# A change to a kernel

A Trainium2 kernel in raw Bass. Each change is traced through the code before it is run; then its result is given, and at the end why.

## The inputs

From the reference program:

~~~python
kernel_name = 'mk_perceiver_d1_seqx_r4_670a15'
~~~

The reference program's inputs, by name, type and shape:

~~~text
x: float32 [4, 256, 256]
ctx_1024: float32 [4, 4096, 256]
L0_xattn_w1_w: float32 [256, 256]
L0_xattn_w1_b: float32 [256]
L0_xattn_w2_w: float32 [256, 512]
L0_xattn_w2_b: float32 [256]
L0_attn_q_w: float32 [256, 256]
L0_attn_q_b: float32 [256]
L0_attn_k_w: float32 [256, 256]
L0_attn_k_b: float32 [256]
L0_attn_v_w: float32 [256, 256]
L0_attn_v_b: float32 [256]
L0_attn_o_w: float32 [256, 256]
L0_attn_o_b: float32 [256]
L0_ffn_gate_w: float32 [8, 256]
L0_ffn_wg: float32 [8, 1024, 256]
L0_ffn_wu: float32 [8, 1024, 256]
L0_ffn_wd: float32 [8, 256, 1024]
~~~

## The kernel

This version passes the check below. Parts that the changes do not touch are left out, as marked.

~~~python
import concourse.bass as bass
from concourse import mybir
from contextlib import ExitStack
F32 = mybir.dt.float32
F32R = mybir.dt.float32r
I32 = mybir.dt.int32
BF16 = mybir.dt.bfloat16
ALU = mybir.AluOpType
ACT = mybir.ActivationFunctionType
X_AXIS = mybir.AxisListType.X
P = 128
BATCH, NTOK, D = 4, 256, 256
KEYS = 4096
TOK = BATCH * NTOK
TILES = TOK // P
TPB = NTOK // P
DUOS = TILES // 2
DC = D // P
KT = KEYS // P
BANK = 512
TPG = BANK // P
CHUNKS = KEYS // BANK
PIECES = KEYS // BANK
PAIR = 2
PAIRS = KT // PAIR
HEADS, DH, WIN = 16, 16, 64
HPC = P // DH
KEY0 = [0, P - WIN]
STRIPS = 3
UNITS = [(t, hc) for t in range(2) for hc in range(DC)]
QUAD = 32
QUADS = P // QUAD
SIDES = 2
GROUPS = SIDES
WORK = [(b, u) for b in range(BATCH) for u in range(len(UNITS))]
LOOK = 3
GROUP0 = [GROUPS * n for n in range(len(WORK) + 1)]
E, INNER, TOPK = 8, 1024, 2
# ... lines 39 to 45 left out
PLACES = 4
SPARE = P
PICKS = TOPK * TILES
# ... lines 49 to 55 stand in the diff
ROWS_BANK = [7, 7, 1, 2, 3]
ROWS_HEADS = [len(UNITS), 2 * len(UNITS), 3 * len(UNITS), len(WORK) - 2, len(WORK)]
BLOCKS = TILES + 1
WARM_ROUTED = [1, 1, 6, 4, 2, 1]
RING = 3
UPS = 3
# ... lines 62 to 66 left out
NORM_SECOND = 5
RAW, SPLIT, VALS = 6, 3, 6
# ... lines 69 to 77 stand in the diff
LOWEST = -3.0e38
MASKED = -1.0e30
FIRST = 1
def perceiver(nc, x, ctx, ctx_cols, first_weights, w2_b, second_weights, third_weights, o_b, up_weights, down_weights, out):
    stack = ExitStack()
    with stack:
        def sb(name, cols, dt=F32):
            return stack.enter_context(nc.sbuf_tensor(name, [P, cols], dt))
        def sem(name):
            return stack.enter_context(nc.semaphore(name))
# ... lines 88 to 109 left out
        v_wide = v_wide_f.rearrange("p (t h n) -> p t h n", t=BATCH * STRIPS, h=HEADS)
# ... lines 111 to 116 left out
        x3n = x3n_f.rearrange("p (t d) -> p t d", t=TILES)
        place_row = place_row_f.bitcast(BF16).rearrange("p (i r) -> p i r", i=PICKS)
        xrT = xrT_f.rearrange("p (c n) -> p c n", c=DC)
# ... lines 120 to 123 left out
        _, last_tokens, same = cut(region_w, [RAW * DC * BANK - 2 * P, P, P])
        before_last = sb("tokens_before_last", 1)
        xr_t = sb("residual", TILES * D)
        xr = xr_t[:, :].rearrange("p (t d) -> p t d", t=TILES)
# ... lines 128 to 132 left out
            return [stack.enter_context(nc.sbuf_tensor(f"{name}_{part}", [P, cols], F32R)) for part in ("high", "low")]
# ... lines 134 to 137 left out
        late_rows = sb("late_rows", TPB * D)[:, :].rearrange("p (t d) -> p t d", t=TPB)
# ... lines 139 to 141 left out
        w_hi, w_lo = [t[:, 0:RING * DC * BANK].rearrange("p (r c n) -> p r c n", r=RING, c=DC) for t in wide_parts]
# ... lines 143 to 145 left out
        qwT, kwT, vwT, owT, gwT, qbc, kbc, vbc = cut(third_sb, [DC * D] * 4 + [DC * E] + [DC] * 3)
        qwT, kwT, vwT, owT, gwT = [part.rearrange("p (c n) -> p c n", c=DC) for part in (qwT, kwT, vwT, owT, gwT)]
        gate = sb("centred_gate", DC * E)[:, :].rearrange("p (c e) -> p c e", c=DC)
        even_share, gate_mean = sb("even_share", P), sb("gate_mean", E)
        ident = sb("ident", P)
        zeros = sb("zeros", D + 1)[:, :]
        row_numbers, row_number = sb("row_numbers", P, BF16)[:, :], sb("row_number", 1)
        spare_row, minus_spare, spare_i = sb("spare_row", 1), sb("minus_spare", 1), sb("spare_rows", 1, I32)
        tile_of_token = sb("tile_of_token", PICKS * PAIR, BF16)[:, :].rearrange("p (i a) -> p i a", a=PAIR)
        each_tile = sb("each_tile", EVEN, BF16)[:, :]
# ... lines 156 to 162 stand in the diff
        earlier, ones = sb("earlier", P, BF16), sb("ones", P, BF16)
        b2r = sb("b2_rows", D)
        obr = sb("ob_rows", D)
        eps_c, minus_half = sb("eps", 1), sb("minus_half", 1)
        bn = sb("ln_stats", TILES * 6)[:, :].rearrange("p (t s) -> p t s", t=TILES)
        mv = sb("ln_mean_var", TILES * 2)[:, :].rearrange("p (t s) -> p t s", t=TILES)
        sd, shift = sb("ln_sd", TILES), sb("ln_shift", TILES)
        rstd = sb("ln_rstd", TILES)
# ... lines 171 to 178 left out
        x2nT = xnT
# ... lines 180 to 182 left out
        act_pause, pool_pause = sb("act_pause", 5), sb("pool_pause", PAIRS)
        less_top = sb("logits_below_top", TILES * E)[:, :].rearrange("p (t e) -> p t e", t=TILES)
        level = sb("level_with_top", TILES * E)[:, :].rearrange("p (t e) -> p t e", t=TILES)
        nth = sb("choices", TOPK * BLOCKS * E, BF16)[:, :].rearrange("p (n t e) -> p n t e", n=TOPK, t=BLOCKS)
        top = [sb(f"top{n}", TILES) for n in range(TOPK)]
        winner = [sb(f"winner{n}", TILES) for n in range(TOPK)]
        behind, gsum = sb("behind", TILES), sb("gate_sum", TILES)
        lower_i = sb("lower_i", E * (E + 1))[:, :].rearrange("p (e f) -> p e f", e=E)
# ... lines 191 to 197 stand in the diff
        prob_parts = sb("prob_parts", PARTS * PICKS * PAIR, BF16)[:, :].rearrange("p (v i a) -> p v i a", v=PARTS, a=PAIR)
        place_tile = place_tile_f.bitcast(BF16).rearrange("p (i v j) -> p i v j", i=PICKS, v=PARTS)
# ... lines 200 to 209 left out
        bank = [psum[:, n * BANK:(n + 1) * BANK] for n in range(8)]
        mean_sum = bank[6][:, BANK - E:BANK]
        consts = sem("consts")
        pool_step = sem("pool_step")
# ... lines 214 to 220 left out
        var_ready, sd_ready, xn_ready = sem("var_ready"), sem("sd_ready"), sem("xn_ready")
# ... lines 222 to 232 left out
        proj_done, proj_out = sem("proj_done"), sem("proj_out")
        shifting, bias2_ready = sem("shifting"), sem("bias2_ready")
        rstd_ready, x2_turned, x2T_ready, biased = sem("rstd_ready"), sem("x2_turned"), sem("x2T_ready"), sem("biased")
        zeroed = sem("zeroed")
        masks_ready, sides_ready = sem("masks_ready"), sem("sides_ready")
        local_done, row_max, less_max, local_exp = sem("local_done"), sem("row_max"), sem("less_max"), sem("local_exp")
        halved = sem("halved")
# ... lines 240 to 245 stand in the diff
        behind_ready, gate_exp = sem("behind_ready"), sem("gate_exp_done")
        picks_ready, ranks_done = sem("picks_ready"), sem("ranks_done")
        x3_ready, bias3_ready = [sem(f"x3_ready{s}") for s in range(len(LAST_ROWS))], sem("bias3_ready")
# ... lines 249 to 253 left out
        up_loaded = [sem(f"up_loaded{n}") for n in range(UPS)]
# ... lines 255 to 257 left out
        high_ready, low_ready = sem("high_ready"), sem("low_ready")
# ... lines 259 to 277 left out
        def values_of(b, a, strips):
            return v_wide[:, b * STRIPS:(b + 1) * STRIPS][:, strips, a::SIDES, a * DH:(a + 1) * DH]
        def values_from(part, a):
            return part.rearrange("p (t h d) -> p t h d", h=HEADS, d=DH)[:, :, a::SIDES, :]
        def group_of(k):
            j, g = divmod(k, 2 * DC)
            return w_up[j % UPS].rearrange("p (g c n) -> p g c n", g=2 * DC, c=DC)[:, g]
# ... lines 285 to 308 left out
        def _(sp):
# ... lines 310 to 356 left out
            def load_up(j):
                n = j % UPS
                rows = expert_of(up_weights, j)
                if j >= UPS:
                    sp.wait_ge(low_ready, (j - UPS + 1) * 4)
                sp.dma_start(w_up[n].rearrange("p (m n) -> p m n", m=2), rows.rearrange("a m p n -> p (a m) n")).then_inc(up_loaded[n], 16)
            def load_down(j):
                n = j % 2
                rows = expert_of(down_weights, j)
                if j >= 2:
                    sp.wait_ge(y_done, j - 1)
                sp.dma_start(w_down[n], rows.rearrange("a p n -> p (a n)")).then_inc(down_loaded[n], 16)
            def store_rows(s):
                sp.wait_ge(x3_ready[s], 2 if s < DUOS - 1 else 1)
                if s == DUOS - 1:
                    sp.wait_ge(x3_ready[s + 1], 1)
                sp.dma_start(x3_dram[s * NTOK:(s + 1) * NTOK, :].rearrange("(t p) d -> p t d", p=P),
                             x3n[:, 2 * s:2 * s + 2, :]).then_inc(rows_stored, 16)
# ... lines 375 to 380 stand in the diff
            load_up(1)
            sp.wait_ge(localpv_done, 3 * len(UNITS))
            load_down(0)
            begin_sums(0, TILES // 2, 2)
            store_rows(0)
            sp.wait_ge(localpv_done, len(WORK))
# ... lines 387 to 404 left out
        def _(pool):
# ... lines 406 to 411 left out
            nc.gpsimd.affine_select(out=ident[:, :], in_=ident[:, :], compare_op=ALU.not_equal, fill=1.0, base=0,
                                    pattern=[[-1, P]], channel_multiplier=1).then_inc(first_consts, 1)
# ... lines 414 to 422 left out
            nc.gpsimd.iota(tile_of_token.rearrange("p (n t) a -> p n t a", n=TOPK), pattern=[[0, TOPK], [P, TILES], [0, PAIR]], base=0,
                           channel_multiplier=0, allow_small_or_imprecise_dtypes=True).then_inc(consts, 1)
# ... lines 425 to 440 left out
            nc.gpsimd.affine_select(out=earlier[:, :], in_=ones[:, :], compare_op=ALU.is_gt, fill=0.0, base=0,
                                    pattern=[[1, P]], channel_multiplier=-1).then_inc(consts, 1)
            nc.gpsimd.affine_select(out=lower_i[:, :, 0:E], in_=lower_i[:, :, 0:E], compare_op=ALU.is_gt, fill=0.0, base=0,
                                    pattern=[[1, E], [-1, E]], channel_multiplier=0).then_inc(consts, 1)
# ... lines 445 to 450 left out
            for t in range(TPB):
                nc.gpsimd.affine_select(out=mask[t][:, :], in_=mask[t][:, :], compare_op=ALU.is_ge, fill=MASKED, base=t * P - KEY0[t],
                                        pattern=[[-1, P]], channel_multiplier=1).then_inc(pool_step, 1)
            nc.gpsimd.affine_select(out=head_rows[:, :], in_=head_rows[:, :], compare_op=ALU.is_ge, fill=0.0, base=0,
                                    pattern=[[-DH, HPC]], channel_multiplier=1).then_inc(pool_step, 1)
            pool.wait_ge(pool_step, 8)
            for t in range(TPB):
                nc.gpsimd.affine_select(out=mask[t][:, :], in_=mask[t][:, :], compare_op=ALU.is_ge, fill=MASKED, base=WIN - t * P + KEY0[t],
                                        pattern=[[1, P]], channel_multiplier=-1).then_inc(consts, 1)
            nc.gpsimd.affine_select(out=head_rows[:, :], in_=head_rows[:, :], compare_op=ALU.is_ge, fill=0.0, base=DH - 1,
# ... lines 461 to 472 stand in the diff
                nc.gpsimd.tensor_tensor(sd[:, two], mv[:, two, 1], eps_c[:, :].broadcast_to([P, 2]), ALU.add).then_inc(sd_ready, 1)
                pool.wait_ge(sd_ready, at)
                nc.gpsimd.tensor_tensor(rstd[:, two], sd[:, two], minus_half[:, :].broadcast_to([P, 2]), ALU.pow).then_inc(rstd_ready, 1)
                pool.wait_ge(rstd_ready, done)
            def root_second(b):
                two = slice(2 * b, 2 * b + 2)
                root(b, SECOND_AT[b], ROOT_SECOND[b])
                nc.gpsimd.tensor_tensor(shift[:, two], mv[:, two, 0], rstd[:, two], ALU.mult).then_inc(shifting, 1)
                pool.wait_ge(shifting, b + 1)
                nc.gpsimd.tensor_tensor(shift[:, two], zeros[:, 0:2], shift[:, two], ALU.subtract).then_inc(bias2_ready, 1)
            def rows_biased(b):
                part = xr[:, b * TPB:(b + 1) * TPB, :]
# ... lines 485 to 487 left out
                nc.gpsimd.tensor_tensor(part, part, obr[:, :].rearrange("p (a d) -> p a d", a=1).broadcast_to([P, TPB, D]),
                                        ALU.add).then_inc(biased, 1)
            def add_b2(b):
                part = xr[:, b * TPB:(b + 1) * TPB, :]
                pool.wait_ge(b2_loaded, 16)
                pool.wait_ge(xn_ready, FIRST_AT[b] * TPB)
                nc.gpsimd.tensor_tensor(part, part, b2r[:, :].rearrange("p (a d) -> p a d", a=1).broadcast_to([P, TPB, D]),
                                        ALU.add).then_inc(b2_added, 1)
            highs = PAIRS - len(HIGH_ACT)
            for b in range(BATCH):
# ... lines 498 to 503 stand in the diff
                                            ALU.subtract).then_inc(ctxT_low_pool, 1)
# ... lines 505 to 508 left out
                if b == BATCH - 1:
                    nc.gpsimd.memset(v_wide_f[:, 0:KEPT], 0.0).then_inc(zeroed, 1)
                for g in range(PAIRS):
                    part = ctx_sb[n][:, g * PAIR:(g + 1) * PAIR, :]
                    at = value_slot(b, g)
                    if g not in HIGH_ACT:
                        value_room(pool, b, g)
                        pool.wait_ge(ctx_loaded[n][g // 4], (b // 2) * 16 + 16)
                        nc.gpsimd.tensor_copy(val_hi[:, at], part).then_inc(val_high, 1)
                    if g % 2 == 0:
                        pool.wait_ge(val_high, b * highs + g + 1 - sum(h < g for h in HIGH_ACT))
                        nc.gpsimd.tensor_tensor(val_lo[:, at], part, val_hi[:, at].bitcast(F32), ALU.subtract).then_inc(val_low_pool, 1)
# ... lines 521 to 526 left out
            pool.wait_ge(pv_done, BATCH * PAIRS + FIRST)
            nc.gpsimd.memset(v_wide_f[:, KEPT:], 0.0).then_inc(zeroed, 1)
            def add_halves(n):
                u = WORK[n][1]
                pool.wait_ge(local_exp, n + 1)
# ... lines 532 to 542 stand in the diff
                    pool.wait_ge(heads_ready, GATE_MEAN + 1)
                    nc.gpsimd.tensor_tensor(gate, gwT, gate_mean[:, :].rearrange("p (a e) -> p a e", a=1).broadcast_to([P, DC, E]),
                                            ALU.subtract).then_inc(gate_centred, 1)
                if n == LAST_BIAS:
# ... lines 547 to 557 stand in the diff
                    pool.wait_ge(xgT_ready, j - AHEAD + 1)
# ... lines 559 to 561 left out
            def store_results(j):
# ... lines 563 to 569 left out
                nc.gpsimd.tensor_tensor(pool_pause[:, 0:1], zeros[:, 0:1], zeros[:, 0:1], ALU.add).then_inc(paused, 1)
                pool.indirect_dma_start(
                    out=sum_dram, out_offset=bass.IndirectOffsetOnAxis(ap=token[:, j:j + 1], axis=0),
                    in_=yt[n], in_offset=None, compute_op=ALU.add).then_inc(y_stored[n], 16)
# ... lines 574 to 604 left out
        def _(act):
# ... lines 606 to 609 left out
            def copy(dst, src):
                return nc.scalar.activation(dst, src, ACT.Copy)
# ... lines 612 to 694 left out
            def project_out(b, f):
                act.wait_ge(proj_done, FILL_ORDER.index((b, f)) + 1)
                cols = slice(b * NTOK, (b + 1) * NTOK)
                for c in range(DC):
                    part = bank[7][:, c * NTOK:(c + 1) * NTOK]
                    if f == 0:
                        last = nc.scalar.activation(qT[:, c, cols], part, ACT.Identity, bias=qbc[:, c:c + 1])
                    elif f == 1:
                        for a in range(SIDES):
                            last = nc.scalar.activation(k_side[:, a, c, cols], part, ACT.Identity, bias=kb_side[a][:, c:c + 1],
# ... lines 705 to 712 stand in the diff
                act.wait_ge(less_max, n + 1)
                nc.scalar.activation(local[u], local[u], ACT.Exp, scale=float(DH) ** -0.5).then_inc(local_exp, 1)
            def local_evict(n):
                b, u = WORK[n]
                for g in range(GROUPS):
                    at = GROUP0[n] + g
                    act.wait_ge(local_turned, at + 1)
                    copy(pT[:, at % 4], bank[4 + at % 2].rearrange("p (k n) -> p k n", k=TPG)).then_inc(localT_ready, 1)
            def local_out(n):
                b, u = WORK[n]
                t, hc = UNITS[u]
                act.wait_ge(localpv_done, n + 1)
                last = nc.scalar.activation(headsT[:, hc, b * NTOK + t * P:b * NTOK + (t + 1) * P], bank[6][:, 0:P], ACT.Identity,
                                            bias=vbc[:, hc:hc + 1])
# ... lines 727 to 736 stand in the diff
                copy(xrT[:, :, t0 * P:t1 * P], bank[ROWS_BANK[s]][:, 0:DC * (t1 - t0) * P].rearrange("p (c n) -> p c n", c=DC)).then_inc(p3_act, 1)
            def high(k):
                if k >= RING:
                    j, g = divmod(k - RING, 2 * DC)
                    act.wait_ge((g_done, u_done)[g // 2], j * 2 + g % 2 + 1)
                copy(w_hi[:, k % RING], group_of(k)).then_inc(high_ready, 1)
# ... lines 743 to 747 left out
            for n in range(len(WORK)):
# ... lines 749 to 784 stand in the diff
                if j > 0:
                    act.wait_ge(hid_ready, j)
                nc.scalar.activation(silu[n][:, 0:BANK], bank[0], ACT.Silu).then_inc(silu_ready, 1)
                act.wait_ge(g_done, j * 2 + 2)
                nc.scalar.activation(silu[n][:, BANK:INNER], bank[1], ACT.Silu).then_inc(silu_ready, 1)
                if j + 1 < SLOT_TILES:
                    act.wait_ge(up_loaded[(j + 1) % UPS], 16 * ((j + 1) // UPS + 1))
# ... lines 792 to 809 left out
        def _(dve):
# ... lines 811 to 835 left out
            def key_sides():
                dve.wait_ge(third_loaded, 16)
                then(nc.vector.tensor_reduce(side[:, :], head_rows[:, :].rearrange("p (j a) -> p a j", a=SIDES), axis=X_AXIS, op=ALU.add))
                for a in range(SIDES):
                    for c in range(DC):
                        nc.vector.tensor_tensor(kb_side[a][:, c:c + 1], kbc[:, c:c + 1], side[:, a:a + 1], ALU.mult).then_inc(sides_ready, 1)
                dve.wait_ge(sides_ready, SIDES * DC)
            def first_queries():
                dve.wait_ge(proj_done, 1)
                for c in range(DC):
                    last = nc.vector.tensor_scalar(qT[:, c, 0:NTOK], bank[2][:, c * NTOK:(c + 1) * NTOK], qbc[:, c:c + 1], None, ALU.add)
                last.then_inc(proj_out, 1)
            def first_keys():
                dve.wait_ge(proj_done, 2)
                for a in range(SIDES):
                    for c in range(DC):
# ... lines 852 to 863 stand in the diff
                dve.wait_ge(local_done, n + 1)
# ... lines 865 to 868 left out
                nc.vector.tensor_tensor(by_quad(local[u]), seen_scores(), by_quad(over_keys(hmax[:, u, :])),
                                        ALU.subtract).then_inc(less_max, 1)
            def local_sum(n):
                b, u = WORK[n]
                dve.wait_ge(halved, n + 1)
                nc.vector.tensor_reduce(hsum[:, u, :], halves[n % 2], axis=X_AXIS, op=ALU.add).then_inc(row_sum, 1)
                dve.wait_ge(row_sum, n + 1)
                nc.vector.reciprocal(hinv[:, u, :], hsum[:, u, :]).then_inc(inv_ready, 1)
            for i in range(BATCH // 2):
                for n in range(2):
# ... lines 879 to 892 left out
                    def outputs(b):
                        dve.wait_ge(fused_done, b + 1)
                        dve.wait_ge(b2_added, b + 1)
                        for t in range(TPB):
                            part = xr[:, b * TPB + t, :]
# ... lines 898 to 947 left out
                    for g in range(PAIRS):
# ... lines 949 to 956 left out
                        if b < 2 and g in LATE_NORM:
                            at = (b + 2) * TPB + LATE_NORM.index(g)
# ... lines 959 to 961 left out
                        if b == BATCH - 1 and g == 1:
                            first_queries()
# ... lines 964 to 972 stand in the diff
                    then(nc.vector.tensor_reduce(lsum[:, :], lpart, axis=X_AXIS, op=ALU.add))
                    then(nc.vector.reciprocal(linv[:, :], lsum[:, :]))
                    dve.wait_ge(pv_done, b * PAIRS + PAIRS + FIRST)
                    for c in range(DC):
                        last = nc.vector.tensor_copy(oT[:, c, :], bank[6 + c][:, 0:NTOK])
# ... lines 978 to 981 left out
            def output(s):
                t0, t1 = LAST_ROWS[s]
                dve.wait_ge(biased, t0 // TPB + 1)
                dve.wait_ge(p2c_done, s + 1)
                part = xr[:, t0:t1, :]
                nc.vector.tensor_tensor(part, part, bank[ROWS_BANK[s]][:, 0:(t1 - t0) * D].rearrange("p (t d) -> p t d", t=t1 - t0),
# ... lines 988 to 999 stand in the diff
                                            ALU.subtract, ALU.mult).then_inc(x3_ready[s], 1)
# ... lines 1001 to 1003 left out
            for n in range(len(WORK)):
                if n + 1 < len(WORK):
# ... lines 1006 to 1008 left out
                if n + LOOK < len(WORK):
                    local_max(n + LOOK)
                if n == 0:
                    statistics(range(TILES - TPB, TILES))
            def low(k):
# ... lines 1014 to 1033 stand in the diff
            for n in range(TOPK):
                left = (seen, less_top)[n]
                then(nc.vector.tensor_reduce(top[n][:, :], left, axis=X_AXIS, op=ALU.max))
                then(nc.vector.tensor_tensor(level, left, over_e(top[n]), ALU.is_equal))
                then(nc.vector.tensor_tensor(level, level, ranked, ALU.mult))
                then(nc.vector.tensor_reduce(winner[n][:, :], level, axis=X_AXIS, op=ALU.max))
                nc.vector.tensor_tensor(nth[:, n, 0:TILES, :], ranked, over_e(winner[n]), ALU.is_equal).then_inc(picks_ready, 1)
# ... lines 1041 to 1043 left out
            nc.vector.tensor_tensor(behind[:, :], top[1][:, :], top[0][:, :], ALU.subtract).then_inc(behind_ready, 1)
# ... lines 1045 to 1076 left out
            for n in range(PLACES):
                part = slice(n * PICKS // PLACES, (n + 1) * PICKS // PLACES)
# ... lines 1079 to 1086 left out
            then(nc.vector.tensor_scalar(beside[:, :], found[:, 0], minus_spare[:, :], spare_row[:, :], ALU.mult, ALU.add))
            nc.vector.tensor_tensor(token[:, :], beside[:, :], found[:, 1], ALU.add).then_inc(tokens_ready, 1)
            then(nc.vector.tensor_copy(prob_parts[:, 0], twice(prob[:, :])))
            then(nc.vector.tensor_tensor(prob_rest[:, :], prob[:, :], prob_parts[:, 0, :, 0], ALU.subtract))
            then(nc.vector.tensor_copy(prob_parts[:, 1], twice(prob_rest[:, :])))
            then(nc.vector.tensor_tensor(prob_parts[:, 2], twice(prob_rest[:, :]), prob_parts[:, 1], ALU.subtract))
# ... lines 1093 to 1098 stand in the diff
                dve.wait_ge(xg_turned, j + 1)
                nc.vector.tensor_copy(xgT_hi[:, n], bank[7][:, 0:DC * P]).then_inc(xgT_high, 1)
                dve.wait_ge(xgT_high, j + 1)
                nc.vector.tensor_tensor(xgT_lo[:, n], bank[7][:, 0:DC * P], xgT_hi[:, n].bitcast(F32), ALU.subtract).then_inc(xgT_ready, 1)
# ... lines 1103 to 1159 left out
        def _(pe):
# ... lines 1161 to 1174 left out
            def queries(b):
# ... lines 1176 to 1191 left out
                last.then_inc(x2_turned, 1)
            def project(b, f, out):
# ... lines 1194 to 1204 stand in the diff
                        last = nc.tensor.matmul(out[:, h * NTOK:(h + 1) * NTOK], rows, w, start=c == 0, stop=c == DC - 1)
                last.then_inc(proj_done, 1)
            def local_score(n):
                b, u = WORK[n]
# ... lines 1209 to 1216 stand in the diff
                    if t == 0:
                        last = nc.tensor.matmul(bank[j][:, 0:SIDES * P], qT[quad, hc, first:first + P],
                                                k_side[quad, :, hc, first:first + P], start=False, stop=True)
                    else:
                        for i in range(P // WIN):
                            at = first + i * WIN
# ... lines 1223 to 1226 left out
            for i in range(BATCH // 2):
                for n in range(2):
# ... lines 1229 to 1300 left out
                    for g in range(PAIRS):
                        weigh(g)
                        if b < 2 and g == LATE_TURN:
                            pe.wait_ge(queries_ready, b + 2)
                            setup_turn(b + 2)
# ... lines 1306 to 1314 stand in the diff
                        local_score(0)
                        fused(b)
            def blocks(u, g):
                return [(k, SIDES * k + g) for k in range(TPG)]
# ... lines 1319 to 1326 left out
            def local_weigh(n):
                b, u = WORK[n]
                t, hc = UNITS[u]
                if n > 0:
# ... lines 1331 to 1337 stand in the diff
                for strip, lo, hi in ([(0, 0, P)] if t == 0 else [(1, 0, WIN), (2, WIN, P)]):
                    for g in range(GROUPS):
# ... lines 1340 to 1345 left out
            def project_next(b, f):
                pe.wait_ge(x2T_ready, b + 1)
                if (b, f) != (1, 0):
                    pe.wait_ge(proj_out, FILL_ORDER.index((b, f)))
# ... lines 1350 to 1355 left out
            pe.wait_ge(x1_ready, BATCH + FIRST)
# ... lines 1357 to 1359 left out
            def output_rows(s):
                pe.wait_ge(heads_ready, ROWS_HEADS[s])
# ... lines 1362 to 1368 stand in the diff
                for t in range(t0, t1):
                    for c in range(DC):
                        last = nc.tensor.matmul(bank[ROWS_BANK[s]][:, (t - t0) * D:(t - t0 + 1) * D], headsT[:, c, t * P:(t + 1) * P],
                                                owT[:, c, :], start=c == 0, stop=c == DC - 1)
                last.then_inc(p2c_done, 1)
            def rows_turn3(s):
# ... lines 1375 to 1387 stand in the diff
                        pe.wait_ge(proj_out, FILL_ORDER.index((WORK[n + LOOK][0], 1)) + 1)
                    local_score(n + LOOK)
# ... lines 1390 to 1396 left out
                if n == LAST_TURN:
                    pe.wait_ge(proj_out, FILL_ORDER.index((BATCH - 1, 0)))
                    rows_turn(BATCH - 1)
                if n in FILL_AT:
# ... lines 1401 to 1428 stand in the diff
            for n in range(TOPK):
                keep_warm(WARM_ROUTED[n])
# ... lines 1431 to 1558 left out
~~~

## The check

Each version is built for the chip and then run in the instruction-level simulator with its race detector on. The run must end, and the outputs must be finite and agree with the reference within bounds. A version can fail by a data race, a semaphore race, a deadlock, NaN or inf, wrong values, a read of memory that it has not written, or a refusal by the build. The simulator fills memory that was never written with NaN and refuses most reads of bytes that still belong to an earlier tile.

## Change 1, to the kernel above

~~~diff
--- before.py
+++ after.py
@@ -49,7 +49,7 @@
 WARM = 5
 WARM_SCORES = 3
 KEPT = STRIPS * HEADS * QUAD
-FILLS = ["queries", "keys", "values", "shifted values"]
+FILLS = ["queries", "keys", "values"]
 GATE_MEAN, GATE_CENTRED = 1, 3
 LAST_ROOT, LAST_NORM, LAST_TURN, LAST_BIAS = 2, 3, 4, 5
 LAST_ROWS = [(0, 2), (2, 4), (4, 6), (6, 7), (7, 8)]
@@ -69,9 +69,11 @@
 ON_POOL = [[], [2, 4, 6], [2, 4, 6], [2, 4, 6]]
 TURN_FREE = [14, 16, 12]
 PARTS = 3
-FILL_AT = {0: (2, 0), 1: (2, 1), 2: (1, 2), 3: (1, 3), 6: (3, 0), 7: (3, 1), 8: (2, 2), 9: (2, 3), 11: (3, 2), 12: (3, 3)}
+FILL_AT = {0: (2, 0), 1: (2, 1), 3: (1, 2), 6: (3, 0), 7: (3, 1), 8: (2, 2), 11: (3, 2)}
 ROWS_AT = {5: 0, 10: 1}
-FILL_ORDER = [(0, 0), (0, 1), (0, 2), (0, 3), (1, 0), (1, 1)] + list(FILL_AT.values())
+TURNS_AT = {12: 0, 13: 1}
+ROOTS_AT = {8: 0, 13: 1}
+FILL_ORDER = [(0, 0), (0, 1), (0, 2), (1, 0), (1, 1)] + list(FILL_AT.values())
 HIGH_ACT = [5, 9, 13]
 AHEAD = 4
 EPS = 1e-5
@@ -156,7 +158,7 @@
         priority, first_slot = sb("priority", E), sb("first_slot", E)
         more_start = sb("more_start", MORE * (E - 1))[:, :].rearrange("p (j e) -> p j e", j=MORE)
         mask = [sb(f"mask{t}", P) for t in range(TPB)]
-        ident_b = sb("ident_bf16", P, BF16)
+        pair_b = sb("pair_bf16", P, BF16)
         mask_b = [sb(f"mask{t}_bf16", SIDES * P, BF16) for t in range(TPB)]
         head_rows = sb("head_rows", HPC)
         side = sb("side_rows", SIDES)
@@ -191,7 +193,9 @@
         weighed = sb("weighed", E * (E + 1))[:, :].rearrange("p (e f) -> p e f", e=E)
         past_first = sb("past_first", TILES * E)[:, :].rearrange("p (t e) -> p t e", t=TILES)
         started = sb("started", E * E)[:, :].rearrange("p (e f) -> p e f", e=E)
-        picked = sb("picked", TOPK * TILES * E)[:, :].rearrange("p (n t e) -> p n t e", n=TOPK, t=TILES)
+        picked_f = sb("picked", TOPK * TILES * E)[:, :]
+        picked = picked_f.rearrange("p (n t e) -> p n t e", n=TOPK, t=TILES)
+        late_mask, pairs_f = picked_f, late_rows.rearrange("p t d -> p (t d)")[:, 0:P]
         prob, prob_rest = sb("prob", PICKS), sb("prob_rest", PICKS)
         slot, row_i = sb("slot", PICKS, I32), sb("row_i", PICKS, I32)
         row_of_pick, tile_of_pick = [sb(name, PICKS * PAIR, BF16)[:, :].rearrange("p (i a) -> p i a", a=PAIR) for name in ("row_of_pick", "tile_of_pick")]
@@ -240,6 +244,7 @@
         row_sum, inv_ready, normed = sem("row_sum"), sem("inv_ready"), sem("normed")
         local_turned, localT_ready, localpv_done = sem("local_turned"), sem("localT_ready"), sem("localpv_done")
         heads_ready = sem("heads_ready")
+        shifted = [sem(f"shifted{b}") for b in range(BATCH)]
         p2c_done, heads_added, sd3_ready, rstd3_ready = sem("p2c_done"), sem("heads_added"), sem("sd3_ready"), sem("rstd3_ready")
         p3_done, p3_act = sem("p3_done"), sem("p3_act")
         gate_centred, behind_scaled = sem("gate_centred"), sem("behind_scaled")
@@ -375,6 +380,10 @@
             def begin_sums(t0, t1, added):
                 sp.wait_ge(heads_added, added)
                 sp.dma_start(sum_dram[t0 * P:t1 * P, :].rearrange("(t p) d -> p t d", p=P), xr[:, t0:t1, :]).then_inc(sums_begun, 16)
+            for b in range(BATCH):
+                sp.wait_ge(proj_out, FILL_ORDER.index((b, 2)) + 1)
+                sp.dma_start(v_wide[0:WIN, b * STRIPS + 1], v_wide[WIN:P, b * STRIPS]).then_inc(shifted[b], 16)
+                sp.dma_start(v_wide[WIN:P, b * STRIPS + 1], v_wide[0:WIN, b * STRIPS + 2]).then_inc(shifted[b], 16)
             sp.wait_ge(local_done, len(WORK))
             load_up(0)
             sp.wait_ge(localpv_done, 2 * len(UNITS))
@@ -461,12 +470,24 @@
                                     pattern=[[DH, HPC]], channel_multiplier=-1).then_inc(consts, 1)
             pool.wait_ge(consts, N_CONST)
             pool.wait_ge(first_consts, 3)
-            nc.gpsimd.tensor_copy(mask[1][WIN:P, :], mask[0][WIN:P, :]).then_inc(pool_step, 1)
-            pool.wait_ge(pool_step, 9)
-            nc.gpsimd.tensor_copy(ident_b[:, :], ident[:, :]).then_inc(masks_ready, 1)
-            for t in range(TPB):
-                nc.gpsimd.tensor_copy(mask_b[t][:, :].rearrange("p (a k) -> p a k", a=SIDES),
-                                      mask[t][:, :].rearrange("p (a k) -> p a k", a=1).broadcast_to([P, SIDES, P])).then_inc(masks_ready, 1)
+            def masks():
+                nc.gpsimd.tensor_copy(mask[1][WIN:P, :], mask[0][WIN:P, :]).then_inc(pool_step, 1)
+                pool.wait_ge(pool_step, 9)
+                nc.gpsimd.memset(late_mask, 0.0).then_inc(pool_step, 1)
+                nc.gpsimd.affine_select(out=pairs_f, in_=ident[:, :], compare_op=ALU.not_equal, fill=1.0, base=WIN,
+                                        pattern=[[-1, P]], channel_multiplier=1).then_inc(pool_step, 1)
+                pool.wait_ge(pool_step, 11)
+                nc.gpsimd.affine_select(out=late_mask, in_=late_mask, compare_op=ALU.is_ge, fill=MASKED, base=-WIN,
+                                        pattern=[[-1, P]], channel_multiplier=1).then_inc(pool_step, 1)
+                nc.gpsimd.affine_select(out=pairs_f, in_=pairs_f, compare_op=ALU.not_equal, fill=1.0, base=-WIN,
+                                        pattern=[[-1, P]], channel_multiplier=1).then_inc(pool_step, 1)
+                pool.wait_ge(pool_step, 13)
+                nc.gpsimd.tensor_copy(mask[0][WIN:P, :], late_mask[WIN:P, :]).then_inc(pool_step, 1)
+                pool.wait_ge(pool_step, 14)
+                nc.gpsimd.tensor_copy(pair_b[:, :], pairs_f).then_inc(masks_ready, 1)
+                for t in range(TPB):
+                    nc.gpsimd.tensor_copy(mask_b[t][:, :].rearrange("p (a k) -> p a k", a=SIDES),
+                                          mask[t][:, :].rearrange("p (a k) -> p a k", a=1).broadcast_to([P, SIDES, P])).then_inc(masks_ready, 1)
             def root(rows, at, done):
                 two = slice(2 * rows, 2 * rows + 2)
                 pool.wait_ge(var_ready, at)
@@ -498,6 +519,7 @@
                 n = b % 2
                 if b == 0:
                     root(1, FIRST_AT[1], ROOT_FIRST[1])
+                    masks()
                 for ch in ON_POOL[b]:
                     pool.wait_ge(ctxT_high, b * CHUNKS + ch + 1)
                     nc.gpsimd.tensor_tensor(ctxT_lo[:, split_of(b, ch)], raw[(b * CHUNKS + ch) % RAW], ctxT_hi[:, split_of(b, ch)].bitcast(F32),
@@ -532,11 +554,20 @@
                 nc.gpsimd.tensor_tensor(halves[n % 2], local[u][:, :, 0:WIN], local[u][:, :, WIN:P], ALU.add).then_inc(halved, 1)
             add_halves(0)
             add_halves(1)
+            def root_last(s):
+                part = slice(*LAST_ROWS[s])
+                count = LAST_ROWS[s][1] - LAST_ROWS[s][0]
+                pool.wait_ge(var_ready, 2 * DUOS + s + 1)
+                nc.gpsimd.tensor_tensor(sd[:, part], mv[:, part, 1], eps_c[:, :].broadcast_to([P, count]), ALU.add).then_inc(sd3_ready, 1)
+                pool.wait_ge(sd3_ready, s + 1)
+                nc.gpsimd.tensor_tensor(rstd[:, part], sd[:, part], minus_half[:, :].broadcast_to([P, count]), ALU.pow).then_inc(rstd3_ready, 1)
             for n, (b, u) in enumerate(WORK):
                 pool.wait_ge(inv_ready, n + 1)
                 nc.gpsimd.tensor_tensor(local[u], local[u], over_keys(hinv[:, u, :]), ALU.mult).then_inc(normed, 1)
                 if n + 2 < len(WORK):
                     add_halves(n + 2)
+                if n in ROOTS_AT:
+                    root_last(ROOTS_AT[n])
                 if n == LAST_ROOT:
                     root_second(BATCH - 1)
                 if n == GATE_CENTRED:
@@ -547,11 +578,15 @@
                     rows_biased(BATCH - 1)
             pool.indirect_dma_start(out=xg[AHEAD - 1], out_offset=None, in_=up_weights.rearrange("e m p (a n) -> (e m p a) n", n=D),
                                     in_offset=bass.IndirectOffsetOnAxis(ap=spare_i[:, 0:1], axis=0)).then_inc(spare_gathered, 16)
-            for s in range(2):
+            root_last(2)
+            for s in range(3, len(LAST_ROWS)):
+                root_last(s)
                 pool.wait_ge(rstd3_ready, s + 1)
                 for t in range(*LAST_ROWS[s]):
                     nc.gpsimd.tensor_scalar(x3n[:, t, :], xr[:, t, :], mv[:, t, 0:1], rstd[:, t:t + 1],
                                             ALU.subtract, ALU.mult).then_inc(x3_ready[s], 1)
+            pool.wait_ge(high_ready, 1)
+            nc.gpsimd.tensor_tensor(w_lo[:, 0], group_of(0), w_hi[:, 0].bitcast(F32), ALU.subtract).then_inc(low_ready, 1)
             def gather_rows(j):
                 n = j % AHEAD
                 if j >= AHEAD:
@@ -705,8 +740,7 @@
                                                         scale=side[:, a:a + 1])
                     else:
                         act.wait_ge(zeroed, 2)
-                        strips, width = ((slice(0, STRIPS, 2), BANK), (slice(1, 2), D))[f - 2]
-                        last = copy(values_of(b, c, strips), values_from(bank[7][:, 0:width], c))
+                        last = copy(values_of(b, c, slice(0, STRIPS, 2)), values_from(bank[7], c))
                 last.then_inc(proj_out, 1)
             def local_softmax(n):
                 b, u = WORK[n]
@@ -727,10 +761,6 @@
                 if n == GATE_MEAN:
                     last = copy(gate_mean[:, :], mean_sum)
                 last.then_inc(heads_ready, 1)
-            def root3(s):
-                part = slice(*LAST_ROWS[s])
-                act.wait_ge(var_ready, 2 * DUOS + s + 1)
-                nc.scalar.activation(sd[:, part], mv[:, part, 1], ACT.Sqrt, bias=eps_c[:, :]).then_inc(sd3_ready, 1)
             def rows_turned3(s):
                 t0, t1 = LAST_ROWS[s]
                 act.wait_ge(p3_done, s + 1)
@@ -749,36 +779,23 @@
                 local_evict(n)
                 if n > 0:
                     local_out(n - 1)
-                if n == len(WORK) - 2:
-                    root3(0)
-                    root3(1)
-                    act.wait_ge(up_loaded[0], 16)
-                    high(0)
-                    rows_turned3(1)
                 if n + LOOK < len(WORK):
                     local_softmax(n + LOOK)
-                if n + LOOK == len(WORK) - 1:
-                    nc.scalar.activation(act_pause[:, 2:3], zeros[:, 0:1], ACT.Sqrt)
                 if n == LAST_TURN:
                     rows_turned(BATCH - 1)
                 if n in FILL_AT:
                     project_out(*FILL_AT[n])
-                if n == len(WORK) - LOOK:
-                    rows_turned3(0)
+                if n in TURNS_AT:
+                    rows_turned3(TURNS_AT[n])
                 if n == LAST_NORM:
                     rows_normed(BATCH - 1)
+            rows_turned3(2)
             local_out(len(WORK) - 1)
-            root3(2)
-            root3(3)
-            rows_turned3(2)
-            act.wait_ge(bias3_ready, 1)
-            nc.scalar.activation(x3n[:, 4, :], xr[:, 4, :], ACT.Identity, bias=shift[:, 4:5], scale=rstd[:, 4:5]).then_inc(x3_ready[2], 1)
-            rows_turned3(3)
-            root3(4)
-            rows_turned3(4)
-            nc.scalar.activation(x3n[:, 5, :], xr[:, 5, :], ACT.Identity, bias=shift[:, 5:6], scale=rstd[:, 5:6]).then_inc(x3_ready[2], 1)
+            for s in range(3, len(LAST_ROWS)):
+                rows_turned3(s)
+            act.wait_ge(up_loaded[0], 16)
+            high(0)
             high(1)
-            nc.scalar.activation(act_pause[:, 3:4], zeros[:, 0:1], ACT.Exp)
             def tile_step(j):
                 n = j % 2
                 high(4 * j + 3)
@@ -852,12 +869,11 @@
                         last = nc.vector.tensor_scalar(k_side[:, a, c, 0:NTOK], bank[3][:, c * NTOK:(c + 1) * NTOK], kbc[:, c:c + 1], side[:, a:a + 1],
                                                        ALU.add, ALU.mult)
                 last.then_inc(proj_out, 1)
-            def first_values(f):
-                dve.wait_ge(proj_done, f + 1)
+            def first_values():
+                dve.wait_ge(proj_done, 3)
                 dve.wait_ge(zeroed, 1)
-                strips, out = ((slice(0, STRIPS, 2), bank[2]), (slice(1, 2), bank[3][:, 0:D]))[f - 2]
                 for a in range(SIDES):
-                    last = nc.vector.tensor_copy(values_of(0, a, strips), values_from(out, a))
+                    last = nc.vector.tensor_copy(values_of(0, a, slice(0, STRIPS, 2)), values_from(bank[2], a))
                 last.then_inc(proj_out, 1)
             def local_max(n):
                 b, u = WORK[n]
@@ -964,9 +980,7 @@
                         if b == BATCH - 1 and g == 2:
                             first_keys()
                         if b == BATCH - 1 and g == 6:
-                            first_values(2)
-                        if b == BATCH - 1 and g == 10:
-                            first_values(3)
+                            first_values()
                     if b + 1 < BATCH:
                         ctx_low(b + 1, 0)
                     dve.wait_ge(exp_done, b * (TPB * PIECES) + TPB * PIECES)
@@ -988,12 +1002,7 @@
                                         ALU.add).then_inc(heads_added, 1)
                 dve.wait_ge(heads_added, s + 1)
                 statistics(range(t0, t1))
-            def inverse_root(s):
-                part = slice(*LAST_ROWS[s])
-                dve.wait_ge(sd3_ready, s + 1)
-                nc.vector.reciprocal(rstd[:, part], sd[:, part]).then_inc(rstd3_ready, 1)
             def normalise_rows(s):
-                inverse_root(s)
                 dve.wait_ge(rstd3_ready, s + 1)
                 for t in range(*LAST_ROWS[s]):
                     nc.vector.tensor_scalar(x3n[:, t, :], xr[:, t, :], mv[:, t, 0:1], rstd[:, t:t + 1],
@@ -1014,20 +1023,13 @@
                 dve.wait_ge(high_ready, k + 1)
                 nc.vector.tensor_tensor(w_lo[:, k % RING], group_of(k), w_hi[:, k % RING].bitcast(F32), ALU.subtract).then_inc(low_ready, 1)
             output(2)
-            inverse_root(0)
-            inverse_root(1)
+            normalise_rows(0)
+            normalise_rows(1)
             output(3)
-            low(0)
-            inverse_root(2)
-            dve.wait_ge(rstd3_ready, 3)
-            part = slice(*LAST_ROWS[2])
-            nc.vector.scalar_tensor_tensor(out=shift[:, part], in0=mv[:, part, 0], scalar=-1.0, in1=rstd[:, part],
-                                           op0=ALU.mult, op1=ALU.mult).then_inc(bias3_ready, 1)
+            normalise_rows(2)
             output(4)
-            normalise_rows(3)
-            normalise_rows(4)
             dve.wait_ge(p3_done, len(LAST_ROWS) + 1)
-            seen = bank[4][:, 0:TILES * E].rearrange("p (t e) -> p t e", t=TILES)
+            seen = bank[0][:, 0:TILES * E].rearrange("p (t e) -> p t e", t=TILES)
             def over_e(col):
                 return col[:, :].rearrange("p (t a) -> p t a", a=1).broadcast_to([P, TILES, E])
             ranked = priority[:, :].rearrange("p (a e) -> p a e", a=1).broadcast_to([P, TILES, E])
@@ -1093,6 +1095,7 @@
             for v in range(PARTS):
                 last = nc.vector.tensor_tensor(pairs(place_prob[:, :, v], PICKS), is_tile, per_pick(prob_parts[:, v], EVEN), ALU.mult)
             last.then_inc(probs_placed, 1)
+            dve.wait_ge(low_ready, 1)
             low(1)
             low(2)
             def tile_xgT(j, n):
@@ -1194,11 +1197,7 @@
                 cols = slice(b * NTOK, (b + 1) * NTOK)
                 for h in range(2):
                     for c in range(DC):
-                        if f == 3:
-                            if h == 1:
-                                continue
-                            rows, w = x2nT[:, c, b * NTOK + WIN:b * NTOK + WIN + P], vwT[:, c, :]
-                        elif f < 2:
+                        if f < 2:
                             rows, w = (qwT, kwT)[f][:, c, h * P:(h + 1) * P], x2nT[:, c, cols]
                         else:
                             rows, w = x2nT[:, c, b * NTOK + h * P:b * NTOK + (h + 1) * P], vwT[:, c, :]
@@ -1209,8 +1208,13 @@
                 t, hc = UNITS[u]
                 if n > 0:
                     pe.wait_ge(less_max, n)
-                for j in range(QUADS):
-                    nc.tensor.matmul(bank[j][:, 0:SIDES * P], ident_b[:, :], mask_b[t][:, :], start=True, stop=False)
+                for j in (0, 2, 1, 3):
+                    rows = slice(j // 2 * WIN, (j // 2 + 1) * WIN)
+                    if t == 0:
+                        for i in range(P // WIN):
+                            nc.tensor.matmul(bank[j][i * WIN:(i + 1) * WIN, 0:SIDES * P], pair_b[rows, 0:WIN], mask_b[i][rows, :], start=True, stop=False)
+                    else:
+                        nc.tensor.matmul(bank[j][:, 0:SIDES * P], pair_b[rows, :], mask_b[1][rows, :], start=True, stop=False)
                 first = b * NTOK + t * P
                 for j in range(QUADS):
                     quad = slice(j * QUAD, (j + 1) * QUAD)
@@ -1306,9 +1310,6 @@
                         if b == BATCH - 1 and g == 4:
                             pe.wait_ge(proj_out, 1)
                             project(0, 2, bank[2])
-                        if b == BATCH - 1 and g == 8:
-                            pe.wait_ge(proj_out, 2)
-                            project(0, 3, bank[3])
                     if b + 1 == BATCH:
                         pe.wait_ge(masks_ready, 1 + TPB)
                         pe.wait_ge(proj_out, len(FILLS))
@@ -1331,7 +1332,10 @@
                     pe.wait_ge(heads_ready, n)
                 else:
                     pe.wait_ge(x1_ready, BATCH + FIRST)
-                pe.wait_ge(proj_out, FILL_ORDER.index((b, 2 + t)) + 1)
+                if t == 0:
+                    pe.wait_ge(proj_out, FILL_ORDER.index((b, 2)) + 1)
+                else:
+                    pe.wait_ge(shifted[b], 32)
                 if n == GATE_MEAN:
                     for c in range(DC):
                         nc.tensor.matmul(mean_sum, even_share[:, :], gwT[:, c, :], start=c == 0, stop=c == DC - 1)
@@ -1362,7 +1366,7 @@
                 if s == 0:
                     pe.wait_ge(x2T_ready, BATCH)
                 elif s == 1:
-                    pe.wait_ge(proj_out, FILL_ORDER.index((2, 3)) + 1)
+                    pe.wait_ge(proj_out, FILL_ORDER.index((2, 2)) + 1)
                 else:
                     pe.wait_ge(less_max, len(WORK))
                 t0, t1 = LAST_ROWS[s]
@@ -1375,13 +1379,20 @@
                 t0, t1 = LAST_ROWS[s]
                 pe.wait_ge(heads_added, s + 1)
                 if s == 0:
-                    pe.wait_ge(proj_out, BATCH * len(FILLS))
+                    pe.wait_ge(proj_out, len(FILL_ORDER))
                 if s == 1:
                     pe.wait_ge(p3_act, 1)
                 for c in range(DC):
                     for t in range(t0, t1):
                         last = turn(bank[ROWS_BANK[s]][:, (c * (t1 - t0) + t - t0) * P:(c * (t1 - t0) + t - t0 + 1) * P], xr[:, t, c * P:(c + 1) * P])
                 last.then_inc(p3_done, 1)
+            def logits(s):
+                pe.wait_ge(p3_act, s + 1)
+                for t in range(*LAST_ROWS[s]):
+                    for c in range(DC):
+                        last = nc.tensor.matmul(bank[0][:, t * E:(t + 1) * E], xrT[:, c, t * P:(t + 1) * P], gate[:, c, :],
+                                                start=c == 0, stop=c == DC - 1)
+                return last
             for n in range(len(WORK)):
                 if n + LOOK < len(WORK):
                     if WORK[n + LOOK][1] == 0:
@@ -1401,28 +1412,21 @@
                     project_next(*FILL_AT[n])
                 if n in ROWS_AT:
                     output_rows(ROWS_AT[n])
-                if n == len(WORK) - LOOK:
-                    rows_turn3(0)
+                if n in TURNS_AT:
+                    rows_turn3(TURNS_AT[n])
                 if n == len(WORK) - 2:
-                    rows_turn3(1)
                     output_rows(3)
+                    pe.wait_ge(gate_centred, 1)
+                    logits(0)
+            rows_turn3(2)
+            logits(1)
             local_weigh(len(WORK) - 1)
-            def logits(s):
-                pe.wait_ge(p3_act, s + 1)
-                for t in range(*LAST_ROWS[s]):
-                    for c in range(DC):
-                        last = nc.tensor.matmul(bank[4][:, t * E:(t + 1) * E], xrT[:, c, t * P:(t + 1) * P], gate[:, c, :],
-                                                start=c == 0, stop=c == DC - 1)
-                return last
-            pe.wait_ge(gate_centred, 1)
-            rows_turn3(2)
+            rows_turn3(3)
+            logits(2)
             output_rows(4)
-            rows_turn3(3)
-            logits(0)
+            logits(3)
             rows_turn3(4)
-            for s in range(1, len(LAST_ROWS)):
-                last = logits(s)
-            last.then_inc(p3_done, 1)
+            logits(4).then_inc(p3_done, 1)
             def keep_warm(times):
                 for _ in range(times):
                     nc.tensor.matmul(bank[7][:, 0:D], zeros[:, 0:P], zeros[:, 0:D], start=True, stop=True)
~~~

### Trace

1. The hunks, in order:
- `FILLS` loses "shifted values". `FILL_AT` drops the f=3 entries, `FILL_ORDER` is rebuilt, and `TURNS_AT` and `ROOTS_AT` are new.
- `ident_b` becomes `pair_b`. `late_mask` aliases `picked_f` (128 columns) and `pairs_f` aliases `late_rows`.
- New semaphores `shifted[b]`. SP fills strip 1 of `v_wide` by DMA.
- Pool: `masks()` moves into the loop and is enlarged. `root_last` replaces ACT's `root3` and DVE's reciprocal. Pool normalises s=3,4 and writes `w_lo[:, 0]`.
- ACT: Sqrt work is removed, the turned-row evictions move, and `high(0)` comes later.
- DVE: `first_values` does one fill. `normalise_rows` 0, 1, 2 are on DVE. `seen` moves to bank 0.
- PE: no f=3 projection, 64-row mask matmuls, a `shifted` wait, logits in bank 0 and reordered turns.

2. Fill counts. `FILL_ORDER` is (0,0),(0,1),(0,2),(1,0),(1,1),(2,0),(2,1),(1,2),(3,0),(3,1),(2,2),(3,2): 12 entries. PE waits `proj_out` for `len(FILLS)` = 3 before `local_score(0)`, and DVE supplies those three. Unit n+LOOK=4 needs index (1,1)+1 = 5, n+LOOK=8 needs 7, and n+LOOK=12 needs 10. Each fill precedes its use: (1,1) before the loop, (2,1) at n=1, (3,1) at n=7. `rows_turn(BATCH - 1)` at n=4 waits for 8, and the eighth fill, (1,2), is at n=3. `rows_turn3(0)` at n=12 waits for 12, and (3,2) is at n=11. The counts agree.

3. Does the DMA build the right strip? Strip 0 holds keys 0..127 and strip 2 holds 128..255. `v_wide[0:WIN, b*STRIPS+1]` takes strip 0 partitions 64..127 (keys 64..127). The other half takes strip 2 partitions 0..63 (keys 128..191). That is the old f=3 window `WIN:WIN+P`. The padding was zeroed before the values: DVE waits `zeroed` 1 and ACT waits 2, so `proj_out` carries that order to SP. Both DMAs add 16 to a private semaphore and PE waits 32, the full total of both, which the Trainium skill's DMA page requires before data counts as landed. The reader for t=1, n=2, waits `shifted[0]`.

4. Can SP stall something it later feeds? Its b=3 wait needs 12 fills, met at n=11. `load_up(0)` comes after it, behind `local_done` 16, which it already awaited. No printed wait on the path to n=11 needs a later SP DMA.

5. Mask contents. `pairs_f` is ident plus ones at c=p+64 and c=p-64, so `pair_b[rows, 0:WIN]` is a 64-identity for either half.
- `mask[0]` row m<64 allows c<=m. `late_mask` row 64+m allows c<=m and is copied to `mask[0][WIN:]`. Equal.
- `mask[1]` row m has bases 64 and 0: m<=c<=m+64. Row 64+m comes from the original `mask[0]`: c<=64+m and c>=m. Equal.

So t=0 gives query halves from `mask_b[0]` and `mask_b[1]`, and t=1 repeats `mask_b[1]`. The copy to `mask[1]` is awaited (9) before `mask[0]` is overwritten after 13. The counts 9, 11, 13, 14 match the increments, and `masks_ready` still totals 3.

6. PSUM under those matmuls. For t=0, two `start=True` writes cover partitions 0..63 and 64..127. The Trainium skill's PSUM page says such a write clears bits only in the quadrants it writes, so the second does not undo the first. Do different row tiles meet in a bank? Bank 1 has mask rows 0..63 and score rows 32..63; bank 3 has 64..127 and 96..127. Each score strip lies inside its bank's mask strip, so its rows are not free to run beside it.

7. `pairs_f` sits in `late_rows`. Could DVE's late normalisation at b=0 write it while Pool still uses it? The body is left out. The rows involved are tiles 4..7, whose `rstd` must come from `root` of rows 2 or 3. Pool calls `root(1)` just before `masks()` in its stream, so the natural place for those roots is after it. That evidence favours order but does not prove it. `picked_f` is used only by routing, after PE consumed the masks.

8. Pool's `root_last(0)` at n=8 waits `var_ready` 9, from DVE's `output(0)`. Pool has then issued `add_halves(10)`, so DVE can reach about iteration 9. PE's `output_rows(0)` is at n=5. The DVE iteration for `output(0)` is left out. At n=13 every `add_halves` is issued, so `root_last(1)` cannot starve DVE. `sd` and `rstd` columns are rewritten after second-norm readers, through `x2T_ready`, PE and `p2c_done`.

9. Tail by hand. PE n=12 turns s=0, n=13 turns s=1 (waits `p3_act` 1), and n=14 does `output_rows(3)` and `logits(0)`. After the loop, `rows_turn3(2)` needs `heads_added` 3 from `output(2)`, which DVE issues first. `logits(1)` needs `p3_act` 2, from ACT at n=13. `local_weigh(15)` follows. ACT evicts s=2 before `local_out(15)`, as PE produces them. PE's `rows_turn3(3)` needs `output(3)`; DVE's normalisations before it need `rstd3_ready` 2, supplied at Pool n=13. `output_rows(4)` needs `heads_ready` 16, from `local_out(15)`. `normalise_rows(2)` needs Pool's `root_last(2)`, fed by `output(2)`. The last logits raise `p3_done` to 6, which DVE awaits. No cycle.

10. Bank 0 for logits: was it still being read? `output_rows(3)` waits `less_max` 16 just before, so DVE's last score read is over. Each pair of matmuls for a tile finishes before the next start, so bank-wide clearing loses no open sum. Later expert writes to bank 0 wait for gathered tokens derived from `seen`.

11. `x3_ready`: DVE gives 2 each for s=0,1,2 and Pool 1 each for 3 and 4, matching `store_rows`. `low_ready`: Pool's first, then DVE after `wait_ge(low_ready, 1)`, so increments stay ordered. Pool's `w_lo` input awaits `high_ready` 1, behind `up_loaded[0]`. All these Pool operands are in SBUF.

12. Aliases of `x3n_f` and `xrT_f` are left out, so the earlier writes cannot be fully checked. The printed waits show no fault. The riskiest new access is Pool's write of `pairs_f` in `late_rows`, apparently closed by the later roots that the late rows need; for strip 1 the `shifted` wait of 32 closes it. The forecast is a pass.

Verdict before the run: it passes the check (chance of passing: 77 in 100).

### Result

The version passed the check. It also gave the right result on a Trainium2 chip.

## Why change 1 passed

A near version failed with a data race:

~~~text
RaceCondition: Serialization hazard (Pool instruction with Q7 core 0 writing SBUF partitions 64-79 then Pool instruction with Q7 core 4 writing SBUF partitions 64-79): the earlier instruction is Pool instruction #41 and engine Pool is only synchronized with Pool instructions through #40 when the current instruction issues; two Q7 cores both reading, or both writing, the same 16 SBUF partitions at the same time can corrupt data and hang the Pool engine (seen on trn2 hardware). Make the Pool engine wait for the earlier instruction's completion before it issues the current one.
Earlier instruction:
[cut]
~~~

From that version to this one:

~~~diff
--- before.py
+++ after.py
@@ -473,14 +473,15 @@
             def masks():
                 nc.gpsimd.tensor_copy(mask[1][WIN:P, :], mask[0][WIN:P, :]).then_inc(pool_step, 1)
+                pool.wait_ge(pool_step, 9)
                 nc.gpsimd.memset(late_mask, 0.0).then_inc(pool_step, 1)
-                pool.wait_ge(pool_step, 10)
+                nc.gpsimd.affine_select(out=pairs_f, in_=ident[:, :], compare_op=ALU.not_equal, fill=1.0, base=WIN,
+                                        pattern=[[-1, P]], channel_multiplier=1).then_inc(pool_step, 1)
+                pool.wait_ge(pool_step, 11)
                 nc.gpsimd.affine_select(out=late_mask, in_=late_mask, compare_op=ALU.is_ge, fill=MASKED, base=-WIN,
                                         pattern=[[-1, P]], channel_multiplier=1).then_inc(pool_step, 1)
-                nc.gpsimd.affine_select(out=pairs_f, in_=ident[:, :], compare_op=ALU.not_equal, fill=1.0, base=WIN,
-                                        pattern=[[-1, P]], channel_multiplier=1).then_inc(pool_step, 1)
-                pool.wait_ge(pool_step, 12)
-                nc.gpsimd.tensor_copy(mask[0][WIN:P, :], late_mask[WIN:P, :]).then_inc(pool_step, 1)
                 nc.gpsimd.affine_select(out=pairs_f, in_=pairs_f, compare_op=ALU.not_equal, fill=1.0, base=-WIN,
                                         pattern=[[-1, P]], channel_multiplier=1).then_inc(pool_step, 1)
+                pool.wait_ge(pool_step, 13)
+                nc.gpsimd.tensor_copy(mask[0][WIN:P, :], late_mask[WIN:P, :]).then_inc(pool_step, 1)
                 pool.wait_ge(pool_step, 14)
                 nc.gpsimd.tensor_copy(pair_b[:, :], pairs_f).then_inc(masks_ready, 1)
~~~

The near version differs from this one only in `masks()`. Two of its Pool copies start at partition `WIN` = 64. Pool cores count from the operand's start partition, so core 0 serves partitions 64-79 there, while core 4 serves them in a 128-partition instruction.

After `nc.gpsimd.tensor_copy(mask[1][WIN:P, :], ...)` the new `pool.wait_ge(pool_step, 9)` makes Pool wait for completion before `memset(late_mask, 0.0)` starts core 4 on those partitions. The near version lacked that wait, and its message reports core 0, then core 4, writing 64-79, with the earlier instruction unsynchronized. The operands are cut off, so this pair is likely, not certain.

The near version also issued the `pairs_f` select with base `-WIN` right after the copy into `mask[0][WIN:P, :]`. The final one puts that copy between waits for 13 and 14, so both neighbours are ordered. That second pair alone: not run. On entry, `root(1, ...)` ends with `pool.wait_ge(rstd_ready, done)`.

The rule comes from the message: different Pool cores must not both read, or both write, the same 16 partitions at once. Different tensors do not help. The Trainium skill's GPSIMD page adds that consecutive Pool instructions are no barrier between cores.

The trace in hindsight. The forecast was right, but the trace never asked which Pool core serves partitions 64-79. Step 5 decided the mask part. It recounted 9, 11, 13 and 14 correctly, yet valued the wait for 9 only for the data order on `mask[0]`, not for the core order against the memset. Step 12 looked for the main risk in `pairs_f` in `late_rows`; the near run shows one in the half-partition copies. Step 7 rested on left-out DVE lines ("does not prove it"), step 8 on an estimate ("about iteration 9"), and step 12 on unseen aliases. The simulator pass settles those orders for the checked run; the chip result shows only a right output there.

To carry over. When Pool instructions switch between a start at partition 64 and a start at 0, map each core to its partitions and check for a completion wait at every switch, even where the tensors differ.
